# A change to a kernel

A Trainium2 kernel in raw Bass. Each change is traced through the code before it is run; then its result is given, and at the end why.

## The inputs

From the reference program:

~~~python
kernel_name = 'mk_conv_preact_d4_conv_nchw16_e4bbe3'
~~~

The reference program's inputs, by name, type and shape:

~~~text
x: float32 [16, 16, 256, 256]
L0_conv_weight: float32 [16, 16, 3, 3]
L1_conv_W1: float32 [4, 1, 3, 3]
L1_conv_b1: float32 [4]
L1_conv_Wred: float32 [1, 4, 1, 1]
L1_conv_bred: float32 [1]
L1_conv_Wspan: float32 [9, 1, 1, 1]
L1_conv_bspan: float32 [9]
L1_conv_W2: float32 [16, 64, 3, 3]
L1_conv_b2: float32 [16]
L1_conv_Weca: float32 [3]
L2_conv_w: float32 [16]
L2_conv_b: float32 [1]
~~~

## The kernel

This version passes the check below. Parts that the changes do not touch are left out, as marked.

~~~python
from contextlib import ExitStack
import concourse.bass as bass
from concourse import mybir
IMAGES, CHANNELS, SIDE = 16, 16, 256
FEATURES = 4
BLOCK = 8
BLOCKS = SIDE // BLOCK
HALF = BLOCKS // 2
STEPS = HALF // 2
PAD = SIDE + 2
PIXELS = SIDE * SIDE
PAIRS = BLOCKS // 2
P = 128
GROUPS = 4
ROW_N = CHANNELS * PAD
ROW_F = FEATURES * CHANNELS * PAD
ROWS_S = SIDE + 2
MISH_TOP = 20.0
XSLOTS = 3
def build(nc, x, consts, n_scr, f_scr, s_scr, out):
    f32 = mybir.dt.float32
    ALU = mybir.AluOpType
    ACT = mybir.ActivationFunctionType
    AX = mybir.AxisListType
    ctx = ExitStack()
    with ctx:
        def sb(name, shape):
            return ctx.enter_context(nc.sbuf_tensor(name, shape, f32))
# ... lines 29 to 41 stand in the diff
        junk = [t[:, a, at + SIDE * k:at + SIDE * (k + 1)] for t, at, n in ((mt, 0, 4), (qt, 0, 4), (gt, BLOCK * PAD, 8))
                for a in range(2) for k in range(n)]
        ct = sb("ct", [P, 512])
        ft = sb("ft", [P, 4, GROUPS, PAD])
        ti = sb("ti", [P, 2, GROUPS, PAD])
        w0 = sb("w0", [P, 4, P])
        w0s = sb("w0s", [P, 4, P])
# ... lines 49 to 52 left out
        wl = sb("wl", [P, P])
        wls = sb("wls", [P, P])
        avg = sb("avg", [P, 5, P])
        ident = sb("ident", [P, P])
        bcol = sb("bcol", [P, 3])
        zero = sb("zero", [P, 129])
        expo = sb("expo", [P, 2])
        bnx, bn1, bn3 = (sb(n, [P, PAIRS, 6]) for n in ("bnx", "bn1", "bn3"))
        mvh, gsh, tvh = sb("mvh", [P, 2]), sb("gsh", [P, 4]), sb("tvh", [P, 4])
        mvt, gst, tvt = sb("mvt", [P, 2]), sb("gst", [P, 4]), sb("tvt", [P, 4])
        rs = [sb(f"rs{k}", [P, 2]) for k in range(4)]
        nb0 = sb("nb0", [P, 1])
        sv_new, sv_mid, sv = sb("sv_new", [P, 4]), sb("sv_mid", [P, 4]), sb("sv", [P, 4])
        msum = sb("msum", [P, PAIRS])
        gsum = sb("gsum", [P, PAIRS])
        pooled = sb("pooled", [P, 2])
        gexp = sb("gexp", [P, 1])
        gate = sb("gate", [P, 1])
        ad = sb("ad", [P, 2])
        ab = sb("ab", [P, 2])
        nb2 = sb("nb2", [P, 1])
# ... lines 74 to 78 left out
        inv = sb("inv", [P, 1])
        binv = sb("binv", [P, 1])
        cst = sb("cst", [P, 1])
        vs = sb("vs", [P, SIDE])
        half_sum = sb("half_sum", [P, SIDE])
        dots = sb("dots", [P, BLOCKS])
        osc = sb("osc", [P, BLOCKS])
# ... lines 86 to 94 stand in the diff
        stat_ready, group_ready, var_ready, rstd_ready = (
            [sem(f"{n}_{k}") for k in range(4)] for n in ("stat_ready", "group_ready", "var_ready", "rstd_ready"))
        w0_ready, bias0_ready = sem("w0_ready"), sem("bias0_ready")
        l0_summed, l0_used = sem("l0_summed"), sem("l0_used")
        n_coef, n_made = sem("n_coef"), sem("n_made")
        n_stored = [sem("n_stored_even"), sem("n_stored_odd")]
        SIDES = ("top", "bottom")
        r_loaded = [sem(f"r_{s}_loaded") for s in SIDES]
        f_summed = [sem(f"f_{s}_summed") for s in SIDES]
        f_clamped = [sem(f"f_{s}_clamped") for s in SIDES]
        f_step = sem("f_step")
        f_gate = [sem(f"f_{s}_gate") for s in SIDES]
        f_made = [sem(f"f_{s}_made") for s in SIDES]
        f_stored = [[sem(f"f_{s}_stored_{p}") for p in range(2)] for s in SIDES]
        q_summed, q_made = sem("q_summed"), sem("q_made")
        g_loaded = [sem("g_even_loaded"), sem("g_odd_loaded")]
        ab_summed, ab_mult, ti_made = sem("ab_summed"), sem("ab_mult"), sem("ti_made")
        ti_stored = [sem("ti_even_stored"), sem("ti_odd_stored")]
        e_loaded = [sem("e_even_loaded"), sem("e_odd_loaded")]
        c_summed, c_clamped, c_step, c_gate, c_used = sem("c_summed"), sem("c_clamped"), sem("c_step"), sem("c_gate"), sem("c_used")
        pool_ready, logit_ready, gexp_ready = sem("pool_ready"), sem("logit_ready"), sem("gexp_ready")
        wl_ready, bias2_ready = sem("wl_ready"), sem("bias2_ready")
        z_summed, z_used = sem("z_summed"), sem("z_used")
        ext_ready, ext_turned, ext_wide, lim_ready = sem("ext_ready"), sem("ext_turned"), sem("ext_wide"), sem("lim_ready")
        coef2_ready, y_summed, y_used, y_added = sem("coef2_ready"), sem("y_summed"), sem("y_used"), sem("y_added")
        x2_made, leaky_made = sem("x2_made"), sem("leaky_made")
# ... lines 121 to 127 left out
        CHAIN = (7, 27)
        MADE = 5
        def hold(eng, name, on, value):
            eng.wait_ge(on, value)
            eng.sem_inc(passed[name], 1)
# ... lines 133 to 162 left out
        def blocks(img, b, n):
            return xt[:, bass.ds((img % XSLOTS) * BLOCKS + b, n), 1:SIDE + 1]
        block = ctx.enter_context(nc.Block())
        @block.sync
        def _(sp):
            loads = [(w0[:, :, :], consts["w0"]), (w1[0:121, :], consts["w1"]), (wq[:, :], consts["wq"]),
                     (wab[0:120, :, :], consts["wab"]), (w2[:, :, :], consts["w2"]),
                     (wl[:, :], consts["wl"]), (avg[:, :, :], consts["avg"]), (ident[:, :], consts["ident"]),
# ... lines 171 to 180 stand in the diff
                for dx in range(3):
                    up, down = 32 * dx, 32 * dx + 16
                    last, first, cols = xt[112:128, :, :], xt[0:16, :, :], slice(dx, dx + SIDE)
                    if half == 0:
                        parts = [(up, 1, last, b0, HALF - 1), (up, 0, last, wrap, 1), (down, 0, first, b0 + 1, HALF)]
                    else:
                        parts = [(up, 0, last, b0 - 1, HALF), (down, 0, first, b0 + 1, HALF - 1), (down, HALF - 1, first, wrap, 1)]
                    for at, b, rows, src, n_blocks in parts:
                        sp.dma_start(halo[half][at:at + 16, b:b + n_blocks, :],
                                     rows[:, bass.ds(src, n_blocks), cols]).then_inc(halo_loaded[half], 16)
# ... lines 191 to 195 left out
            def store_bottom(i, h, u):
# ... lines 197 to 199 left out
                sp.dma_start(rows[:, 15 * PAD:16 * PAD], ft[0:32, 2 * u + 1, 0, :]).then_inc(f_stored[1][u], 16)
                sp.dma_start(rows[:, 0:3 * PAD], ft[0:32, 2 * u + 1, 1:4, :].rearrange("p g w -> p (g w)")).then_inc(f_stored[1][u], 16)
# ... lines 202 to 208 left out
            def load_e(c, h, u, buffers):
                hold(sp, "sync", c_summed, c * PAIRS + h * 2 + u + 2 - len(buffers))
                src = s_scr[bass.ds((c % 2) * ROWS_S + (h * 2 + u) * 2 * BLOCK, 18), :].rearrange("(m r) (c w) -> (r c) m w", r=2, w=PAD)
                sp.dma_start(buffers[u % len(buffers)], src).then_inc(e_loaded[u], 16)
            def phase_a(i, c, n):
                if c is not None:
                    for u in range(2):
                        hold(sp, "sync", f_stored[1][u], (c + 1) * STEPS * 48 + 16)
                        hold(sp, "sync", ti_stored[u], (c + 1) * STEPS * 16 + 16)
                def step(h, u, first, last):
# ... lines 219 to 226 stand in the diff
                            load_e(c, h, u, e_one)
# ... lines 228 to 240 stand in the diff
                    for k in range(4):
                        hold(sp, "sync", n_made, n * 6 + (2, 4, 5, 6)[k])
                        sp.dma_start(n_scr[8 * BLOCK * k + 1:8 * BLOCK * (k + 1) + 1, :]
                                     .rearrange("(b r) (c w) -> (r c) b w", r=BLOCK, c=CHANNELS),
                                     n_stage[:, k % 2, 0:8, :]).then_inc(n_stored[k % 2], 16)
                if t is not None:
                    for half in range(2):
                        hold(sp, "sync", out_made[half], (t + 1) * HALF)
# ... lines 249 to 255 stand in the diff
                sp.dma_start(scr[row, :].rearrange("(p w) -> p w", w=129), zero[0:rows, :]).then_inc(borders_in, 16)
            hold(sp, "sync", borders_in, 128)
            hold(sp, "sync", x_wrapped, 2)
            load_halo(0, 0)
            load_halo(0, 1)
            rounds(phase_a, phase_b, sp)
            hold(sp, "sync", out_stored, IMAGES * 128 + 16)
        @block.gpsimd
        def _(pool):
# ... lines 265 to 271 left out
            def rstd(img, k, src):
                hold(pool, "gpsimd", var_ready[k], img + 1)
                nc.gpsimd.tensor_tensor(rs[k][:, :], src[:, 2:4], expo[:, :], ALU.pow).then_inc(rstd_ready[k], 1)
            def load_r(i, h, u, half):
                hold(pool, "gpsimd", f_summed[half], i * HALF + h * 2 + u + 1)
                src = n_scr[bass.ds((h * 2 + u + half * HALF) * BLOCK, BLOCK + 2), :]
# ... lines 278 to 280 left out
            def load_g(i, h, u, last):
                hold(pool, "gpsimd", f_stored[0][u], (i * STEPS + h + 1) * 16 + 16)
                if u == 0:
                    hold(pool, "gpsimd", f_stored[0][1], (i * STEPS + h + 1) * 16 + 16)
                elif not last:
                    hold(pool, "gpsimd", f_stored[0][0], (i * STEPS + h + 2) * 16 + 16)
                hold(pool, "gpsimd", ab_summed, (i * HALF + h * 2 + u) * 2 + 2)
                src = f_scr[bass.ds((h * 2 + u) * BLOCK, BLOCK + 2), :]
                pool.dma_start(gt[0:120, u, 0:ROW_N - 2],
# ... lines 290 to 295 stand in the diff
                def step(h, u, first, last):
                    if not last:
                        load_r(i, h, u, 0)
# ... lines 299 to 309 stand in the diff
            pe.wait_ge(consts_in, 144)
            pe.wait_ge(const_made, MADE)
            def group_stats(img, k, small, mv, mats):
                pe.wait_ge(stat_ready[k], img + 1)
                for m, mat in enumerate(mats):
                    last = nc.tensor.matmul(small[:, 2 * m:2 * m + 2], avg[:, mat, :], mv[:, :], start=True, stop=True)
                last.then_inc(group_ready[k], 1)
            def conv1(i, h, u, half):
                pe.wait_ge(r_loaded[half], (i * HALF + h * 2 + u + 1) * 16)
                pe.wait_ge(f_made[half], i * HALF + h * 2 + u + 1)
# ... lines 320 to 322 left out
                last.then_inc(f_summed[half], 1)
            def reduce(i, h, u, g):
                pe.wait_ge(f_made[1], i * HALF + h * 2 + u + 2)
                pe.wait_ge(q_made, (i * HALF + h * 2 + u) * 2 + g + 1)
                nc.tensor.matmul(psum[:, 4, :], wq[:, :], ft[:, 2 * u + 1, 2 * g:2 * g + 2, 1:SIDE + 1],
                                 start=True, stop=True).then_inc(q_summed, 1)
            def spans(i, h, u, g):
                pe.wait_ge(g_loaded[u], (i * STEPS + h + 1) * 16)
                pe.wait_ge(ti_made, (i * HALF + h * 2 + u) * 2 + g + 1)
                for k in range(2):
                    for pl in range(4):
                        rhs = gt[0:120, u, :].rearrange("p (c w) -> p c w", w=PAD)[:, 4 * pl + 2 * g:4 * pl + 2 * g + 2, 0:SIDE]
                        last = nc.tensor.matmul(psum[32 * pl:32 * pl + 32, 5 + k, :], wab[0:120, k, :], rhs, start=True, stop=True)
                last.then_inc(ab_summed, 1)
            def conv2(c, h, u, buffers):
                pe.wait_ge(e_loaded[u], (c * STEPS + h + 1) * 16)
                pe.wait_ge(c_used, c * PAIRS + h * 2 + u + 1)
                for k in range(6):
                    for s in range(4):
# ... lines 342 to 347 stand in the diff
                    if i is not None:
                        if not last:
                            conv1(i, h, u, 0)
                            conv1(i, h, u, 1)
                        if lag:
                            reduce(i, *lag, 0)
                        if not first:
                            spans(i, h - 1, u, 0)
                    if c is not None and lag:
                        if first:
                            pe.wait_ge(coef3_ready, c + 1)
                        conv2(c, *lag, e_two if i is None else e_one)
                    if i is not None:
                        if lag:
# ... lines 362 to 384 stand in the diff
                for half in range(2):
                    with pe.Fori(0, 4) as m:
                        for u in range(2):
                            if n is not None:
                                q = m * 2 + u
                                pe.wait_ge(l0_used, n * PAIRS + 8 * half + q + 1)
                                for k in range(3):
# ... lines 392 to 395 left out
                            for v in range(2) if t is not None else ():
                                k = m * 4 + 2 * u + v
                                if half == 0:
                                    pe.wait_ge(z_used, (t * PAIRS + k) * 2 + 2)
                                else:
                                    pe.wait_ge(y_used, t * PAIRS + k + 1)
                                nc.tensor.matmul(psum[:, 2 + v, :], wls[:, :], blocks(t, 2 * k, 2),
                                                 start=True, stop=True).then_inc((z_summed, y_summed)[half], 1)
                    if half == 0 and t is not None:
                        pe.wait_ge(ext_ready, t + 1)
                        nc.tensor.transpose(small_t[0:2, 8:8 + P], ext[:, :], ident[:, :]).then_inc(ext_turned, 1)
                        pe.wait_ge(ext_wide, t + 1)
                        nc.tensor.matmul(small_t[:, 0:2], ext_r[:, :], ident[0:2, 0:2], start=True, stop=True).then_inc(lim_ready, 1)
                if n is not None:
                    group_stats(n, 1, small_h, mvh, (0,))
                if t is not None:
                    for k in range(PAIRS):
                        pe.wait_ge(y_added, t * PAIRS + k + 5)
                        last = nc.tensor.matmul(psum[:, 5, :], avg[:, 3, :], blocks(t, 2 * k, 2),
# ... lines 415 to 420 stand in the diff
            act.wait_ge(consts_in, 144)
            act.wait_ge(const_made, MADE)
            nc.scalar.preload_act_table_set("natural_log_exp_and_others")
            def mish_gate(buf, wait_on, wait_at, done, step_sem, at, total=None):
                act.wait_ge(wait_on, wait_at)
                nc.scalar.activation(buf, buf, ACT.Exp).then_inc(step_sem, 1)
# ... lines 427 to 429 left out
                nc.scalar.activation(buf, buf, ACT.Ln, bias=0.5, scale=0.5).then_inc(step_sem, 1)
                act.wait_ge(step_sem, at + 3)
                nc.scalar.activation(buf, buf, ACT.Exp, scale=-1.0, accum_out=total).then_inc(done, 1)
            def features(i, h, u, half):
                mish_gate(mt[:, half, :], f_clamped[half], i * HALF + h * 2 + u + 1, f_gate[half], f_step,
                          (i * HALF + h * 2 + u) * 6 + 3 * half)
            def reduced(i, h, u, g, old):
                act.wait_ge(q_summed, (i * HALF + h * 2 + u) * 2 + g + 4)
                if old:
                    act.wait_ge(ti_made, (i * HALF + h * 2 + u - 1) * 2 + 1)
# ... lines 440 to 449 stand in the diff
                        wrap(n)
                    lag = behind(i, h, u, first, last)
                    if i is not None and not last:
                        features(i, h, u, 0)
                    if i is not None and lag:
                        reduced(i, *lag, 0, not first)
                    if i is not None and not last:
                        features(i, h, u, 1)
                    if c is not None and lag:
                        at, tile = lag
                        mish_gate(ct[:, :], c_clamped, c * PAIRS + at * 2 + tile + 1, c_gate, c_step,
# ... lines 461 to 471 stand in the diff
                            k = m * 4 + u
                            act.wait_ge(y_summed, t * PAIRS + k + 1)
                            act.wait_ge(y_added, t * PAIRS + k + 1)
                            nc.scalar.activation(yt[:, u, :], psum[:, 2 + u % 2, :],
                                                 ACT.Identity, scale=inv[:, :], bias=binv[:, :]).then_inc(y_used, 1)
                            nc.scalar.activation(blocks(t, 2 * k, 2), blocks(t, 2 * k, 2),
                                                 ACT.Identity, scale=ad[:, 0:1], bias=cst[:, :]).then_inc(x2_made, 1)
                if n is not None:
                    act.wait_ge(n_coef, n + 1)
                    for k in range(4):
# ... lines 482 to 486 left out
                        nc.scalar.activation(n_stage[:, k % 2, 0:8, 1:SIDE + 1], blocks(n, 8 * k, 8),
                                             ACT.Identity, scale=sv_new[:, 2:3], bias=sv_new[:, 3:4]).then_inc(n_made, 1)
                if t is not None:
                    act.wait_ge(coef3_ready, t + 2)
                    for b in range(HALF, BLOCKS):
                        nc.scalar.activation(blocks(t, b, 1), blocks(t, b, 1), ACT.Identity,
                                             scale=osc[:, b:b + 1], bias=obi[:, b:b + 1]).then_inc(out_made[1], 1)
# ... lines 494 to 496 left out
        def _(dve):
# ... lines 498 to 502 left out
            linked = [0, 0]
            HEAD, TAIL = 0, 1
            def link(side, img, ins):
                linked[side] += 1
                ins.then_inc(chain[side], 1)
                hold(dve, "vector", chain[side], img * CHAIN[side] + linked[side])
# ... lines 509 to 512 left out
            def aggregate(side, img, done, bn, dst):
                hold(dve, "vector", done, (img + 1) * PAIRS)
                link(side, img, V.bn_aggr(dst, bn[:, :, :].rearrange("p a b -> p (a b)")))
            def group_rstd(side, img, k, sets):
                small, gs, tv = ((small_h, gsh, tvh), (small_t, gst, tvt))[side]
                dve.wait_ge(group_ready[k], img + 1)
                link(side, img, V.tensor_copy(gs[:, 0:2 * sets], small[:, 0:2 * sets]))
                for s in range(sets):
                    last = V.scalar_tensor_tensor(out=tv[:, s:s + 1], in0=gs[:, 2 * s:2 * s + 1], scalar=gs[:, 2 * s:2 * s + 1],
                                                  in1=gs[:, 2 * s + 1:2 * s + 2], op0=ALU.mult, op1=ALU.subtract)
                link(side, img, last)
                V.tensor_scalar(tv[:, 2:2 + sets], tv[:, 0:sets], -1.0, 1e-5, ALU.mult, ALU.add).then_inc(var_ready[k], 1)
                dve.wait_ge(rstd_ready[k], img + 1)
            def clamp(i, h, u, half):
                dve.wait_ge(f_summed[half], i * HALF + h * 2 + u + 2)
                V.tensor_scalar(mt[:, half, :], psum[:, 2 * half:2 * half + 2, :].rearrange("p a b -> p (a b)"),
                                MISH_TOP, None, ALU.min).then_inc(f_clamped[half], 1)
            def features(i, h, u, half):
                dve.wait_ge(f_gate[half], i * HALF + h * 2 + u + 1)
                dve.wait_ge(f_stored[half][u], (i * STEPS + h) * (16, 48)[half] + 16)
                if half:
                    dve.wait_ge(q_summed, (i * HALF + h * 2 + u) * 2 + 1)
                for g in range(2):
                    last = V.scalar_tensor_tensor(
                        out=ft[:, 2 * u + half, 2 * g:2 * g + 2, 1:SIDE + 1],
                        in0=mt[:, half, 512 * g:512 * g + 512].rearrange("p (c w) -> p c w", w=SIDE), scalar=1.0,
                        in1=psum[:, 2 * half + g, :].rearrange("p (c w) -> p c w", w=SIDE),
                        op0=ALU.subtract, op1=ALU.mult, reverse0=True)
                last.then_inc(f_made[half], 1)
            def inverted(i, h, u, g):
                if g == 0:
                    dve.wait_ge(q_made, (i * HALF + h * 2 + u + 1) * 2 + 1)
                    dve.wait_ge(ti_stored[u], (i * STEPS + h) * 16 + 16)
                dve.wait_ge(ab_summed, (i * HALF + h * 2 + u) * 2 + g + 5)
                dst = ti[:, u, 2 * g:2 * g + 2, 1:SIDE + 1]
                V.tensor_tensor(dst, psum[:, 5, :].rearrange("p (c w) -> p c w", w=SIDE),
                                qt[:, u, 512 * g:512 * g + 512].rearrange("p (c w) -> p c w", w=SIDE),
# ... lines 550 to 555 stand in the diff
                    if i is not None and not last:
# ... lines 557 to 569 stand in the diff
                        V.tensor_scalar(ct[:, :], psum[:, 7, :], bcol[:, 2:3], MISH_TOP, ALU.add, ALU.min).then_inc(c_clamped, 1)
                    if i is not None and not last:
                        features(i, h, u, 1)
                    if i is not None and not first:
                        inverted(i, h - 1, u, 1)
                    if c is not None and lag:
                        dve.wait_ge(c_gate, c * PAIRS + at * 2 + tile + 1)
# ... lines 577 to 623 stand in the diff
                            q = m * 2 + (8 * half + u)
                            if n is not None:
                                dve.wait_ge(l0_summed, n * PAIRS + q + 1)
                                V.scalar_tensor_tensor(out=blocks(n, 2 * q, 2), in0=psum[:, u, :].rearrange("p (b w) -> p b w", w=SIDE),
                                                       scalar=nb0[:, :], in1=blocks(n, 2 * q, 2),
                                                       op0=ALU.add, op1=ALU.add).then_inc(l0_used, 1)
                            if t is not None and half == 0:
                                for v in range(2):
                                    k = m * 4 + 2 * u + v
                                    dve.wait_ge(z_summed, t * PAIRS + k + 1)
                                    V.tensor_reduce(mnmx[:, 0, bass.ds(k, 1)], psum[:, 2 + v, :], AX.X, ALU.max).then_inc(z_used, 1)
                                    V.tensor_reduce(mnmx[:, 1, bass.ds(k, 1)], psum[:, 2 + v, :], AX.X, ALU.min).then_inc(z_used, 1)
                            if t is not None and half == 1:
                                for v in range(2):
                                    k = m * 4 + 2 * u + v
                                    dve.wait_ge(y_used, t * PAIRS + k + 3)
                                    y = yt[:, 2 * u + v, :]
                                    V.scalar_tensor_tensor(out=y, in0=y, scalar=0.1, in1=y, op0=ALU.mult, op1=ALU.max).then_inc(leaky_made, 1)
                            if n is not None:
                                dve.wait_ge(l0_used, n * PAIRS + q + 3)
                                V.bn_stats(bn1[:, bass.ds(q, 1), :], blocks(n, 2 * q, 2)).then_inc(x1_stats, 1)
                            if t is not None and half == 1:
                                for v in range(2):
                                    k = m * 4 + 2 * u + v
                                    dve.wait_ge(x2_made, t * PAIRS + k + 1)
# ... lines 649 to 676 left out
                if n is not None:
# ... lines 678 to 681 left out
                    V.scalar_tensor_tensor(out=sv_new[:, 3:4], in0=gsh[:, 0:1], scalar=-1.0, in1=rs[1][:, 0:1],
                                           op0=ALU.mult, op1=ALU.mult).then_inc(n_coef, 1)
                if t is not None:
                    aggregate(TAIL, t, x3_stats, bn3, mvt[:, :])
                    V.scalar_tensor_tensor(out=mvt[:, 1:2], in0=mvt[:, 0:1], scalar=mvt[:, 0:1], in1=mvt[:, 1:2],
                                           op0=ALU.mult, op1=ALU.add).then_inc(stat_ready[3], 1)
# ... lines 688 to 695 left out
                    for b in range(BLOCKS):
                        last = V.scalar_tensor_tensor(out=junk[b].rearrange("p (b w) -> p b w", b=1), in0=blocks(t, b, 1), scalar=gm3[:, 0:1],
                                                      in1=vs[:, :].rearrange("p (b w) -> p b w", b=1), op0=ALU.add, op1=ALU.mult,
                                                      accum_out=dots[:, b:b + 1])
                    link(TAIL, t, last)
                    link(TAIL, t, V.tensor_scalar(dots[:, :], dots[:, :], 0.0, None, ALU.is_gt))
                    V.tensor_scalar(osc[:, :], dots[:, :], rs[3][:, 0:1], 1.0, ALU.mult, ALU.add)
                    V.tensor_scalar(obi[:, :], dots[:, :], gm3[:, 2:3], None, ALU.mult).then_inc(coef3_ready, 1)
                    hold(dve, "vector", coef3_ready, t + 2)
                    for b in range(HALF):
                        V.tensor_scalar(blocks(t, b, 1), blocks(t, b, 1), osc[:, b:b + 1], obi[:, b:b + 1],
# ... lines 707 to 715 stand in the diff
    c = {}
    w0 = np.zeros((P, 4, P), np.float32)
    w1 = np.zeros((121, P), np.float32)
    wq = np.zeros((P, P), np.float32)
    wab = np.zeros((120, 2, 32), np.float32)
    w2 = np.zeros((P, 6, 32), np.float32)
    for r in range(BLOCK):
# ... lines 723 to 749 left out
    avg = np.zeros((P, 5, P), np.float32)
    wl = np.zeros((P, P), np.float32)
# ... lines 752 to 769 left out
    bcol = np.zeros((P, 3), np.float32)
# ... lines 771 to 776 left out
def kernel(x, L0_conv_weight, L1_conv_W1, L1_conv_b1, L1_conv_Wred, L1_conv_bred, L1_conv_Wspan, L1_conv_bspan,
# ... lines 778 to 791 left out
    n_scr = nc.dram_tensor("normalised", [SIDE + 2, ROW_N], f32, kind="Internal").ap()
    f_scr = nc.dram_tensor("top_features", [SIDE // 2 + 2, ROW_F], f32, kind="Internal").ap()
    s_scr = nc.dram_tensor("shuffled", [2 * (SIDE + 2), ROW_F], f32, kind="Internal").ap()
# ... lines 795 to 798 left out
~~~

## The check

Each version is built for the chip and then run in the instruction-level simulator with its race detector on. The run must end, and the outputs must be finite and agree with the reference within bounds. A version can fail by a data race, a semaphore race, a deadlock, NaN or inf, wrong values, a read of memory that it has not written, or a refusal by the build. The simulator fills memory that was never written with NaN and refuses most reads of bytes that still belong to an earlier tile. The race detector takes semaphore waits and drains, with what follows from them, as order. Queue order serves between TensorE's matmuls and transposes, except in the row-tile case below; on another engine it does not order a compute instruction's write after an earlier compute instruction's read, whatever the distance. It also counts as data races, when nothing orders them, two engines on one PSUM bank and 32-partition quadrant, reads included; two matmuls from different row tiles of one tiling mode into one bank and quadrant; and two Pool instructions in which different Q7 cores both read or both write the same 16 partitions, the cores being counted from each operand's start partition. A wait on an engine's compute instruction covers its earlier compute instructions. Most reads of SBUF or PSUM bytes last written under another tensor's name are refused, padding included.

## Change 1, to the kernel above

~~~diff
--- before.py
+++ after.py
@@ -29,13 +29,14 @@
         def sem(name):
             return ctx.enter_context(nc.semaphore(name))
         xt = sb("xt", [P, XSLOTS * BLOCKS, PAD])
-        e_tile = sb("e_tile", [P, 9, PAD])
+        near = sb("near", [P, 17 * PAD])
+        e_tile = near[:, 0:9 * PAD].rearrange("p (t w) -> p t w", w=PAD)
+        rt = near[:, 9 * PAD:17 * PAD].rearrange("p (a w) -> p a w", a=2)
         gt = sb("gt", [P, 2, ROW_N])
-        halo = [gt[0:96, half, 0:HALF * SIDE].rearrange("p (b w) -> p b w", w=SIDE) for half in range(2)]
+        halo = [t[0:96, 0:HALF * SIDE].rearrange("p (b w) -> p b w", w=SIDE) for t in (gt[:, 0, :], near)]
         e_one = [e_tile[:, :, :]]
         e_two = [e_tile[:, :, :], gt[:, 0, 0:9 * PAD].rearrange("p (t w) -> p t w", w=PAD)]
         n_stage = gt[:, :, 0:BLOCK * PAD].rearrange("p a (b w) -> p a b w", w=PAD)
-        rt = sb("rt", [P, 2, GROUPS * PAD])
         mt = sb("mt", [P, 2, GROUPS * SIDE])
         yt = mt[:, :, :].rearrange("p a (b w) -> p (a b) w", w=512)
         qt = sb("qt", [P, 2, GROUPS * SIDE])
@@ -86,9 +87,10 @@
         obi = sb("obi", [P, BLOCKS])
         gm3 = sb("gm3", [P, 4])
         psum = ctx.enter_context(nc.psum_tensor("psum", [P, 8, 512], f32))
-        small_h, small_t = psum[:, 4, :], psum[:, 7, :]
+        small_h, small_t = psum[:, 1, :], psum[:, 7, :]
         consts_in, borders_in, const_made = sem("consts_in"), sem("borders_in"), sem("const_made")
-        x_loaded, x_wrapped = sem("x_loaded"), sem("x_wrapped")
+        x_loaded = [sem("x_even_loaded"), sem("x_odd_loaded")]
+        x_wrapped = sem("x_wrapped")
         halo_loaded = [sem("halo_top_loaded"), sem("halo_bottom_loaded")]
         chain = [sem("chain_head"), sem("chain_tail")]
         x_stats, x1_stats, x3_stats = sem("x_stats"), sem("x1_stats"), sem("x3_stats")
@@ -171,10 +173,15 @@
                      (bcol[:, :], consts["bcol"])]
             for dst, src in loads:
                 sp.dma_start(dst, src).then_inc(consts_in, 16)
-            def load_x(n):
-                for r in range(BLOCK):
-                    sp.dma_start(xt[16 * r:16 * r + 16, bass.ds((n % XSLOTS) * BLOCKS, BLOCKS), 1:SIDE + 1],
-                                 x[bass.ds(n, 1), :, r:SIDE:BLOCK, :].rearrange("a c b w -> (a c) b w")).then_inc(x_loaded, 16)
+            def load_x(n, h, u):
+                if not (isinstance(n, int) and n == 0 and h == 0):
+                    hold(sp, "sync", x_loaded[u], (n * STEPS + h) * 32)
+                for k in range(2):
+                    b = h * 4 + (2 * u + k)
+                    src = x[bass.ds(n, 1), :, bass.ds(b * BLOCK, BLOCK), :]
+                    sp.dma_start(xt[:, bass.ds((n % XSLOTS) * BLOCKS + b, 1), 1:SIDE + 1].rearrange("p b w -> p (b w)"),
+                                 bass.AP(src.tensor, src.offset, [[SIDE, BLOCK], [PIXELS, CHANNELS], [1, SIDE]])
+                                 ).then_inc(x_loaded[u], 16)
             def load_halo(n, half):
                 b0 = (n % XSLOTS) * BLOCKS + half * HALF
                 wrap = (n % XSLOTS) * BLOCKS + (1 - half) * (BLOCKS - 1)
@@ -219,8 +226,6 @@
                     if i is None:
                         load_e(c, h, u, e_two)
                         return
-                    if last and u == 0 and n is not None:
-                        hold(sp, "sync", x_wrapped, (n + 1) * 2)
                     if not last:
                         store_top(i, h, u)
                         if c is not None:
@@ -228,13 +233,18 @@
                         store_bottom(i, h, u)
                     if not first:
                         store_ti(i, h - 1, u)
-                    if last and n is not None:
-                        hold(sp, "sync", ab_summed, (i * HALF + HALF + u - 1) * 2 + 4)
-                        load_halo(n, u)
-                    if first and u == 0 and n is not None:
-                        if not isinstance(n, int):
+                    if last and u == 0 and n is not None:
+                        hold(sp, "sync", x_wrapped, (n + 1) * 2)
+                        hold(sp, "sync", f_summed[1], (i + 1) * HALF + 1)
+                        if c is not None:
+                            hold(sp, "sync", c_summed, (c + 1) * PAIRS + 1)
+                        load_halo(n, 1)
+                        hold(sp, "sync", ab_summed, (i * HALF + HALF - 1) * 2 + 4)
+                        load_halo(n, 0)
+                    if n is not None and not last:
+                        if first and u == 0 and not isinstance(n, int):
                             hold(sp, "sync", out_stored, (n - 2) * 128 + 16)
-                        load_x(n)
+                        load_x(n, h, u)
                 steps(step, i, sp)
             def phase_b(t, n):
                 if n is not None:
@@ -249,7 +259,8 @@
                     for r in range(BLOCK):
                         sp.dma_start(out[bass.ds(t, 1), :, r:SIDE:BLOCK, :].rearrange("a c b w -> (a c) b w"),
                                      xt[16 * r:16 * r + 16, bass.ds((t % XSLOTS) * BLOCKS, BLOCKS), 1:SIDE + 1]).then_inc(out_stored, 16)
-            load_x(0)
+            for k in range(PAIRS):
+                load_x(0, k // 2, k % 2)
             hold(sp, "sync", const_made, MADE)
             for scr, row, rows in ((n_scr, 0, ROW_N // 129), (n_scr, SIDE + 1, ROW_N // 129), (f_scr, 0, P), (f_scr, SIDE // 2 + 1, P),
                                    (s_scr, 0, P), (s_scr, SIDE + 1, P), (s_scr, ROWS_S, P), (s_scr, ROWS_S + SIDE + 1, P)):
@@ -290,6 +301,7 @@
                                bass.AP(src.tensor, src.offset, [[1, 3], [ROW_N, 40], [1, ROW_N - 2]])).then_inc(g_loaded[u], 16)
             def phase_a(i, c, n):
                 if i is None:
+                    prepare(c, n)
                     return
                 for k in range(2):
                     hold(pool, "gpsimd", n_stored[k], (i + 1) * 32)
@@ -299,11 +311,20 @@
                         load_r(i, h, u, 1)
                     if not first:
                         load_g(i, h - 1, u, last)
+                    if last and u == 1:
+                        prepare(c, n)
                 steps(step, i, pool)
+            def prepare(t, n):
+                if n is not None:
+                    rstd(n, 0, tvh)
+                if t is not None:
+                    rstd(t, 2, tvt)
             def phase_b(t, n):
-                for k, img, src in ((0, n, tvh), (2, t, tvt), (1, n, tvh), (3, t, tvt)):
-                    if img is not None:
-                        rstd(img, k, src)
+                if n is not None:
+                    rstd(n, 1, tvh)
+                if t is not None:
+                    rstd(t, 3, tvt)
+            prepare(None, 0)
             rounds(phase_a, phase_b, pool)
         @block.tensor
         def _(pe):
@@ -342,6 +363,20 @@
                         rhs = buffers[u % len(buffers)][:, s + k // 3:s + k // 3 + 5:4, k % 3:k % 3 + SIDE]
                         last = nc.tensor.matmul(psum[32 * s:32 * s + 32, 7, :], w2[:, k, :], rhs, start=(k == 0), stop=(k == 5))
                 last.then_inc(c_summed, 1)
+            def prepare(t, n):
+                if t is not None:
+                    pe.wait_ge(pool_ready, t + 1)
+                    nc.tensor.matmul(small_t[:, 0:1], avg[:, 4, :], pooled[:, 0:1], start=True, stop=True).then_inc(logit_ready, 1)
+                if n is not None:
+                    group_stats(n, 0, small_h, mvh, (0, 1))
+                    pe.wait_ge(w0_ready, (n + 1) * 4)
+                    for k in range(3):
+                        nc.tensor.matmul(small_h[:, 8:9], w0s[:, k, :], gsh[:, 0:1], start=(k == 0), stop=False)
+                    nc.tensor.matmul(small_h[:, 8:9], w0s[0:96, 3, :], gsh[0:96, 2:3], start=False, stop=True).then_inc(bias0_ready, 1)
+                if t is not None:
+                    group_stats(t, 2, small_t, mvt, (0,))
+                    pe.wait_ge(wl_ready, (t + 1) * 2)
+                    nc.tensor.matmul(small_t[:, 4:5], wl[:, :], ab[:, 1:2], start=True, stop=True).then_inc(bias2_ready, 1)
             def phase_a(i, c, n):
                 def step(h, u, first, last):
                     lag = behind(i, h, u, first, last)
@@ -362,23 +397,14 @@
                             reduce(i, *lag, 1)
                         if not first:
                             spans(i, h - 1, u, 1)
+                    if last and u == 0:
+                        prepare(c, n)
                 if i is None:
                     hold(pe, "tensor", coef3_ready, c + 1)
                 steps(step, i, pe)
+                if i is None:
+                    prepare(c, n)
             def phase_b(t, n):
-                if t is not None:
-                    pe.wait_ge(pool_ready, t + 1)
-                    nc.tensor.matmul(small_t[:, 0:1], avg[:, 4, :], pooled[:, 0:1], start=True, stop=True).then_inc(logit_ready, 1)
-                if n is not None:
-                    group_stats(n, 0, small_h, mvh, (0, 1))
-                    pe.wait_ge(w0_ready, (n + 1) * 4)
-                    for k in range(3):
-                        nc.tensor.matmul(small_h[:, 8:9], w0s[:, k, :], gsh[:, 0:1], start=(k == 0), stop=False)
-                    nc.tensor.matmul(small_h[:, 8:9], w0s[0:96, 3, :], gsh[0:96, 2:3], start=False, stop=True).then_inc(bias0_ready, 1)
-                if t is not None:
-                    group_stats(t, 2, small_t, mvt, (0,))
-                    pe.wait_ge(wl_ready, (t + 1) * 2)
-                    nc.tensor.matmul(small_t[:, 4:5], wl[:, :], ab[:, 1:2], start=True, stop=True).then_inc(bias2_ready, 1)
                 if n is not None:
                     for half in range(2):
                         hold(pe, "tensor", halo_loaded[half], (n + 1) * 144)
@@ -415,6 +441,7 @@
                                                 start=(k == 0), stop=(k == PAIRS - 1))
                     last.then_inc(swap_summed, 1)
                     group_stats(t, 3, small_t, mvt, (0, 2))
+            prepare(None, 0)
             rounds(phase_a, phase_b, pe)
         @block.scalar
         def _(act):
@@ -440,10 +467,15 @@
                 nc.scalar.activation(qt[:, u, g * 512:(g + 1) * 512], psum[:, 4, :], ACT.Relu,
                                      bias=bcol[:, 0:1]).then_inc(q_made, 1)
             def wrap(n):
-                act.wait_ge(x_loaded, (n + 1) * 128)
+                for u in range(2):
+                    act.wait_ge(x_loaded[u], (n + 1) * STEPS * 32)
                 b = bass.ds((n % XSLOTS) * BLOCKS, BLOCKS)
                 nc.scalar.activation(xt[:, b, 0:1], xt[:, b, SIDE:SIDE + 1], ACT.Copy).then_inc(x_wrapped, 1)
                 nc.scalar.activation(xt[:, b, SIDE + 1:SIDE + 2], xt[:, b, 1:2], ACT.Copy).then_inc(x_wrapped, 1)
+            def prepare(t, n):
+                if t is not None:
+                    act.wait_ge(logit_ready, t + 1)
+                    nc.scalar.activation(gexp[:, :], small_t[:, 0:1], ACT.Exp, scale=1.0 / PIXELS).then_inc(gexp_ready, 1)
             def phase_a(i, c, n):
                 def step(h, u, first, last):
                     if last and u == 0 and n is not None:
@@ -461,11 +493,13 @@
                                   (c * PAIRS + at * 2 + tile) * 3, total=gsum[:, bass.ds(at * 2 + tile, 1)])
                     if i is not None and lag:
                         reduced(i, *lag, 1, not first)
+                    if last and u == 0:
+                        prepare(c, n)
                 steps(step, i, act)
+                if i is None:
+                    prepare(c, n)
             def phase_b(t, n):
                 if t is not None:
-                    act.wait_ge(logit_ready, t + 1)
-                    nc.scalar.activation(gexp[:, :], small_t[:, 0:1], ACT.Exp, scale=1.0 / PIXELS).then_inc(gexp_ready, 1)
                     act.wait_ge(coef2_ready, t + 1)
                     with act.Fori(0, 4) as m:
                         for u in range(4):
@@ -550,6 +584,46 @@
                                 ALU.mult).then_inc(ab_mult, 1)
                 dve.wait_ge(ab_mult, (i * HALF + h * 2 + u) * 2 + g + 1)
                 V.tensor_tensor(dst, psum[:, 6, :].rearrange("p (c w) -> p c w", w=SIDE), dst, ALU.add).then_inc(ti_made, 1)
+            def prepare(t, n):
+                linked[HEAD] = linked[TAIL] = 0
+                if t is not None:
+                    link(TAIL, t, V.tensor_copy(sv[:, :], sv_mid[:, :]))
+                if not (isinstance(n, int) and n == 0) and not (isinstance(t, int) and t == IMAGES - 1):
+                    V.tensor_copy(sv_mid[:, :], sv_new[:, :])
+                if t is not None:
+                    dve.wait_ge(c_used, (t + 1) * PAIRS + 1)
+                    link(TAIL, t, V.reduce_sum(pooled[:, 0:1], msum[:, :], AX.X))
+                    link(TAIL, t, V.reduce_sum(pooled[:, 1:2], gsum[:, :], AX.X))
+                    link(TAIL, t, V.tensor_scalar(pooled[:, 1:2], pooled[:, 1:2], -float(PIXELS // BLOCK), bcol[:, 2:3], ALU.add, ALU.mult))
+                    V.tensor_scalar(pooled[:, 0:1], pooled[:, 0:1], pooled[:, 1:2], None, ALU.add).then_inc(pool_ready, 1)
+                if n is not None:
+                    aggregate(HEAD, n, x_stats, bnx, mvh[:, :])
+                    V.scalar_tensor_tensor(out=mvh[:, 1:2], in0=mvh[:, 0:1], scalar=mvh[:, 0:1], in1=mvh[:, 1:2],
+                                           op0=ALU.mult, op1=ALU.add).then_inc(stat_ready[0], 1)
+                    group_rstd(HEAD, n, 0, 2)
+                    for k in range(3):
+                        V.tensor_scalar(w0s[:, k, :], w0[:, k, :], rs[0][:, 0:1], None, ALU.mult).then_inc(w0_ready, 1)
+                    V.tensor_scalar(w0s[:, 3, :], w0[:, 3, :], rs[0][:, 1:2], None, ALU.mult).then_inc(w0_ready, 1)
+                if t is not None:
+                    dve.wait_ge(gexp_ready, t + 1)
+                    link(TAIL, t, V.tensor_scalar(gate[:, :], gexp[:, :], 1.0, None, ALU.add))
+                    link(TAIL, t, V.reciprocal(gate[:, :], gate[:, :]))
+                    V.tensor_scalar(ad[:, 0:1], gate[:, :], sv[:, 2:3], 1.0, ALU.mult, ALU.add)
+                    link(TAIL, t, V.tensor_scalar(ad[:, 1:2], gate[:, :], sv[:, 3:4], None, ALU.mult))
+                    V.tensor_scalar(mvt[:, 0:1], sv[:, 0:1], ad[:, 0:1], ad[:, 1:2], ALU.mult, ALU.add)
+                    link(TAIL, t, V.tensor_scalar(mvt[:, 1:2], sv[:, 1:2], ad[:, 0:1], ad[:, 0:1], ALU.mult, ALU.mult))
+                    V.scalar_tensor_tensor(out=mvt[:, 1:2], in0=mvt[:, 0:1], scalar=mvt[:, 0:1], in1=mvt[:, 1:2],
+                                           op0=ALU.mult, op1=ALU.add).then_inc(stat_ready[2], 1)
+                if n is not None:
+                    dve.wait_ge(bias0_ready, n + 1)
+                    link(HEAD, n, V.tensor_scalar(nb0[:, :], small_h[:, 8:9], -1.0, None, ALU.mult))
+                if t is not None:
+                    group_rstd(TAIL, t, 2, 1)
+                    link(TAIL, t, V.tensor_scalar(ab[:, 0:1], rs[2][:, 0:1], ad[:, 0:1], None, ALU.mult))
+                    V.tensor_scalar(ab[:, 1:2], ad[:, 1:2], gst[:, 0:1], rs[2][:, 0:1], ALU.subtract, ALU.mult).then_inc(wl_ready, 1)
+                    V.tensor_scalar(wls[:, :], wl[:, :], ab[:, 0:1], None, ALU.mult).then_inc(wl_ready, 1)
+                    dve.wait_ge(bias2_ready, t + 1)
+                    link(TAIL, t, V.tensor_scalar(nb2[:, :], small_t[:, 4:5], bcol[:, 1:2], None, ALU.add))
             def phase_a(i, c, n):
                 def step(h, u, first, last):
                     lag = behind(i, h, u, first, last)
@@ -557,13 +631,15 @@
                         clamp(i, h, u, 0)
                         clamp(i, h, u, 1)
                     if n is not None and not first:
-                        dve.wait_ge(x_loaded, (n + 1) * 128)
-                        k = (h - 1) * 2 + u
-                        V.bn_stats(bnx[:, bass.ds(k, 1), :], blocks(n, 2 * k, 2)).then_inc(x_stats, 1)
+                        pairs = () if last and u else (u, 1) if last else (u,)
+                        for p in pairs:
+                            dve.wait_ge(x_loaded[p], (n * STEPS + h) * 32)
+                            k = (h - 1) * 2 + p
+                            V.bn_stats(bnx[:, bass.ds(k, 1), :], blocks(n, 2 * k, 2)).then_inc(x_stats, 1)
+                    if i is not None and not last:
+                        features(i, h, u, 0)
                     if i is not None and not first:
                         inverted(i, h - 1, u, 0)
-                    if i is not None and not last:
-                        features(i, h, u, 0)
                     if c is not None and lag:
                         at, tile = lag
                         dve.wait_ge(c_summed, c * PAIRS + at * 2 + tile + 2)
@@ -577,47 +653,12 @@
                         V.scalar_tensor_tensor(out=ct[:, :], in0=ct[:, :], scalar=1.0, in1=psum[:, 7, :],
                                                op0=ALU.subtract, op1=ALU.mult,
                                                accum_out=msum[:, bass.ds(at * 2 + tile, 1)]).then_inc(c_used, 1)
+                    if last and u == 0:
+                        prepare(c, n)
                 steps(step, i, dve)
+                if i is None:
+                    prepare(c, n)
             def phase_b(t, n):
-                linked[HEAD] = linked[TAIL] = 0
-                if t is not None:
-                    link(TAIL, t, V.tensor_copy(sv[:, :], sv_mid[:, :]))
-                if not (isinstance(n, int) and n == 0) and not (isinstance(t, int) and t == IMAGES - 1):
-                    V.tensor_copy(sv_mid[:, :], sv_new[:, :])
-                if t is not None:
-                    dve.wait_ge(c_used, (t + 1) * PAIRS + 1)
-                    link(TAIL, t, V.reduce_sum(pooled[:, 0:1], msum[:, :], AX.X))
-                    link(TAIL, t, V.reduce_sum(pooled[:, 1:2], gsum[:, :], AX.X))
-                    link(TAIL, t, V.tensor_scalar(pooled[:, 1:2], pooled[:, 1:2], -float(PIXELS // BLOCK), bcol[:, 2:3], ALU.add, ALU.mult))
-                    V.tensor_scalar(pooled[:, 0:1], pooled[:, 0:1], pooled[:, 1:2], None, ALU.add).then_inc(pool_ready, 1)
-                if n is not None:
-                    aggregate(HEAD, n, x_stats, bnx, mvh[:, :])
-                    V.scalar_tensor_tensor(out=mvh[:, 1:2], in0=mvh[:, 0:1], scalar=mvh[:, 0:1], in1=mvh[:, 1:2],
-                                           op0=ALU.mult, op1=ALU.add).then_inc(stat_ready[0], 1)
-                    group_rstd(HEAD, n, 0, 2)
-                    for k in range(3):
-                        V.tensor_scalar(w0s[:, k, :], w0[:, k, :], rs[0][:, 0:1], None, ALU.mult).then_inc(w0_ready, 1)
-                    V.tensor_scalar(w0s[:, 3, :], w0[:, 3, :], rs[0][:, 1:2], None, ALU.mult).then_inc(w0_ready, 1)
-                if t is not None:
-                    dve.wait_ge(gexp_ready, t + 1)
-                    link(TAIL, t, V.tensor_scalar(gate[:, :], gexp[:, :], 1.0, None, ALU.add))
-                    link(TAIL, t, V.reciprocal(gate[:, :], gate[:, :]))
-                    V.tensor_scalar(ad[:, 0:1], gate[:, :], sv[:, 2:3], 1.0, ALU.mult, ALU.add)
-                    link(TAIL, t, V.tensor_scalar(ad[:, 1:2], gate[:, :], sv[:, 3:4], None, ALU.mult))
-                    V.tensor_scalar(mvt[:, 0:1], sv[:, 0:1], ad[:, 0:1], ad[:, 1:2], ALU.mult, ALU.add)
-                    link(TAIL, t, V.tensor_scalar(mvt[:, 1:2], sv[:, 1:2], ad[:, 0:1], ad[:, 0:1], ALU.mult, ALU.mult))
-                    V.scalar_tensor_tensor(out=mvt[:, 1:2], in0=mvt[:, 0:1], scalar=mvt[:, 0:1], in1=mvt[:, 1:2],
-                                           op0=ALU.mult, op1=ALU.add).then_inc(stat_ready[2], 1)
-                if n is not None:
-                    dve.wait_ge(bias0_ready, n + 1)
-                    link(HEAD, n, V.tensor_scalar(nb0[:, :], small_h[:, 8:9], -1.0, None, ALU.mult))
-                if t is not None:
-                    group_rstd(TAIL, t, 2, 1)
-                    link(TAIL, t, V.tensor_scalar(ab[:, 0:1], rs[2][:, 0:1], ad[:, 0:1], None, ALU.mult))
-                    V.tensor_scalar(ab[:, 1:2], ad[:, 1:2], gst[:, 0:1], rs[2][:, 0:1], ALU.subtract, ALU.mult).then_inc(wl_ready, 1)
-                    V.tensor_scalar(wls[:, :], wl[:, :], ab[:, 0:1], None, ALU.mult).then_inc(wl_ready, 1)
-                    dve.wait_ge(bias2_ready, t + 1)
-                    link(TAIL, t, V.tensor_scalar(nb2[:, :], small_t[:, 4:5], bcol[:, 1:2], None, ALU.add))
                 for half in range(2):
                     with dve.Fori(0, 4) as m:
                         for u in range(2):
@@ -707,9 +748,11 @@
                                         ALU.mult, ALU.add).then_inc(out_made[0], 1)
                 assert linked[HEAD] == (0 if n is None else CHAIN[HEAD]), linked
                 assert linked[TAIL] == (0 if t is None else CHAIN[TAIL]), linked
-            dve.wait_ge(x_loaded, 128)
+            for u in range(2):
+                dve.wait_ge(x_loaded[u], STEPS * 32)
             for k in range(PAIRS):
                 last = V.bn_stats(bnx[:, k, :], xt[:, 2 * k:2 * k + 2, 1:SIDE + 1]).then_inc(x_stats, 1)
+            prepare(None, 0)
             rounds(phase_a, phase_b, dve)
 def _weights(L0, W1, b1, Wred, bred, Wspan, bspan, W2, b2, Weca, w, b):
     import numpy as np
~~~

### Trace

1. Hunks in diff order.
- `near` [P, 17*258] replaces `e_tile` and `rt`; `halo[0]` is in `gt[:,0]`, `halo[1]` in `near`.
- `small_h` moves from PSUM bank 4 to bank 1; `x_loaded` becomes two semaphores.
- `load_x(n,h,u)` loads two blocks per step through a hand-made AP.
- Sync step: halo loads are regrouped under holds on `f_summed[1]`, `c_summed` and `ab_summed`.
- Start-up issues 16 `load_x(0, k // 2, k % 2)` calls.
- Pool, PE, ACT and DVE: the head of `phase_b` becomes `prepare(t,n)`, run at the last step, after the steps for `i is None`, and as `prepare(None, 0)` before `rounds` on Pool, PE and DVE.
- ACT `wrap` waits on both `x_loaded`; DVE `bn_stats` goes pair by pair; `features(…,0)` goes ahead of `inverted(…,0)`.

2. Space and shapes. 9*258 + 8*258 = 17*258 = 4386 elements, so the total is unchanged. `halo[1]` needs 16*256 = 4096 of 4386, and `halo[0]` 4096 of 4128. `rt` is [P, 2, 1032] as before. All three views of `near` carry one tensor name. The halos write partitions 0 to 95 only; `w1[0:121, :]` points to a constant row at partition 120, which they spare. This closes.

3. `load_x`. The source AP [[256,8],[65536,16],[1,256]] orders partitions as r*16+c, as the old loads did; the 128x256 count matches the destination. The 3x40 AP of `load_g` against 120 partitions has the same form. DRAM carries the extra dims, so the partition rule of the Trainium skill's SBUF page for dim 0 is kept.

4. `x_loaded` counts. Each call adds 32 to `x_loaded[u]`. `hold(sp, "sync", x_loaded[u], (n * STEPS + h) * 32)` keeps one pair in flight per semaphore: n=0,h=0 has no hold; h=1 waits 32; n=1,h=0 waits 256. DVE at step h waits `(n * STEPS + h) * 32`, so for h=1,u=0 pair 0 (blocks 0,1) has landed. At h=8,u=0 both pairs 14 and 15 are taken with 256 per image, and u=1 takes none. `wrap` waits (n+1)*256. The Trainium skill's DMA page warns about two DMAs sharing a semaphore; only full multiples of 32 are waited for, and sync issues no later pair on a semaphore before its hold for the earlier ones is met, so this closes.

5. Does `load_halo(n, 1)` overwrite `rt` or `e_tile` while PE reads? The credit of `f_summed` is 1 (`clamp` waits index+2). `f_summed[1] >= (i+1)*HALF+1` covers the last bottom conv1 and the top one before it on PE. `c_summed >= (c+1)*PAIRS+1` covers the last conv2, which runs on PE at (8,0), with its load issued at (7,1). `ab_summed >= (i*16+15)*2+4`, credit 4, covers spans of (7,0), the last reader of `gt[:,0]`. Closed.

6. Is the next `rt` load ordered after the halo reads? Pool holds `n_stored[k], (i + 1) * 32`; that store follows `n_made`, `n_coef`, `x1_stats`, `l0_used` and `l0_summed`. Sync holds `n_made` in `phase_b` before any later `load_e`. Closed.

7. Deadlock at the last step. At (8,0) PE, ACT and DVE finish their lagged work before `prepare`. Pool first does `load_g(7,1)`, needing `ab_summed` 15*2+2 locally, i.e. spans of index 13, and `f_stored[0]` for stores sync issued by (7,1). None needs `prepare`. PE `prepare` waits on DVE's `stat_ready[0]`, DVE on Pool's `rstd`, Pool on `var_ready`: a chain without a cycle.

8. Bank 7 in `prepare(t, …)`. The `pool_ready` wait follows `c_used`, so conv2's bank is free. The ACT read of `small_t[:, 0:1]` precedes `gexp_ready`, and `stat_ready[2]` follows on DVE, before the next PE write. Closed.

9. Bank 1, now `small_h`, first inside `prepare`. At (8,0) DVE `features(i,7,1,0)` has read banks 0 and 1 earlier on its queue; PE waits `stat_ready[0]`, a later DVE instruction. DVE's copy of `small_h[:, 0:4]` precedes `w0_ready`, which PE awaits before the bias matmuls. Closed.

10. Bank 1 after `prepare`. PE ends with the matmul into `small_h[:, 8:9]`, `.then_inc(bias0_ready, 1)`. DVE then waits `bias0_ready` and reads `small_h[:, 8:9]` into `nb0`. In `phase_b`, L0 results go to `psum[:, u, :]`, as DVE's `in0=psum[:, u, :]` shows; u=1 is bank 1. Does anything hold PE's q=1 matmul until the `nb0` read is done?
The printed gate is `pe.wait_ge(l0_used, n * PAIRS + 8 * half + q + 1)`. On DVE, `bn_stats` for q waits `l0_used` at n*16+q+3 when only q+1 uses of this image have been issued, so a start credit of 2 is required. At n=0 the q=0 wait is for 1 and the q=1 wait is for 2, both met by the credit with no L0 use done.

11. Other orders at n=0. PE also holds `halo_loaded[half]` at 144; sync's halo loads for image 0 follow `const_made`, `borders_in` and `x_wrapped`, none of which depends on `nb0`. `w0_ready` precedes `bias0_ready`. The `nb0` read signals only `chain[HEAD]`, through `link`, and DVE waits for that itself. The block of `prepare` that waits `wl_ready`, issued by DVE after `nb0`, is under `t is not None`; the prologue is `prepare(None, 0)`. Lines 392 to 395, the L0 matmuls, are left out; the printed gates show no such wait.

12. Later images. At n=1 with i=0, PE at (8,1) runs `spans(…, 1)`, whose `ti_made` wait needs DVE's `inverted(7,1,0)`, queued after `prepare`; that closes n=1. For t present, `wl_ready` closes it. In the old kernel bank 4 was not touched by L0, so only image 0 is exposed, and only by this move.

13. Consequence. At image 0 PE's `start` matmul to bank 1 and DVE's `nb0` read of bank 1, same quadrants, have no semaphore order. The Trainium skill's PSUM page says that a TensorE write and a VectorE read of one bank and quadrant at once collide; the write also replaces column 8. The race detector counts the pair whatever the timing.

14. Weighing. Loads, halo sharing and wait chains close. The one fault is the unordered bank 1 pair in the first image, met before any output. The forecast is a data race on PSUM bank 1, subject to the unseen L0 lines.

Verdict before the run: it fails with a data race (chance of passing: 10 in 100).

### Result

The version failed with a data race.

~~~text
PsumBankConflict: PSUM bank conflict (core 0): DVE READ(psum) and the earlier PE WRITE(psum) both use PSUM bank 1, partitions 0-31, and nothing orders them: the earlier instruction is PE instruction #14 and engine DVE is only synchronized with PE instructions through #6.
Prior Instruction I-2052 :  PE Matmult out=[dt.float32@psum_set+512:[[4096, 128], [1, 512]]] in=[dt.float32@gt_set:R[PE_tmp_2050][[8256, 96], [1, 512]], dt.float32@w0s_set+384:[[512, 96], [1, 128]]] start_tensor_calc=False stop_tensor_calc=True tile_size=(128, 128) tile_position=(0, 0)  update:S[l0_summed]++1
Current Instruction I-5697 : DVE TensorScalarPtr wait:S[bias0_ready]>=1 out=[dt.float32@nb0_set:[[1, 128], [1, 1]]] in=[dt.float32@psum_set+520:[[4096, 128], [1, 1]], -1] op0=AluOpType.mult reverse0=False op1=AluOpType.bypass reverse1=False apply_transpose=False is_tensor_scalar_addr=False is_scalar_tensor_tensor=False is_tensor_tensor_scan=False negate_second_output=False  update:S[chain_head]++1
~~~

## Trying a fix

Steps 9 to 13 found this: PE instruction #14 is the q=1 L0 matmul into `psum_set+512`, bank 1. The DVE read of `psum_set+520` into `nb0` is only synchronized with PE through #6. The repair must hold the L0 matmuls until link 4 on `chain[HEAD]`.

~~~diff
--- before.py
+++ after.py
@@ -408,4 +408,5 @@
                 if n is not None:
                     for half in range(2):
+                        hold(pe, "tensor", chain[0], n * CHAIN[0] + 4)
                         hold(pe, "tensor", halo_loaded[half], (n + 1) * 144)
                 for half in range(2):
~~~

Each image gives `chain[0]` seven links: `bn_aggr`, two in `group_rstd`, then the `nb0` read as the fourth. PE now waits for that read before any L0 matmul. DVE reaches it without phase B, so no cycle forms. Later links are ordered after the counted ones because `link` waits for each, so the new waiter brings no semaphore race. The main risk is a second fault that the first hid in the moved halos or `prepare`. Chance of passing: 73 in 100.

The patched version passed the check.

The run confirms that the wait orders the `nb0` read before the L0 matmuls and that nothing else fails; the patched version was not run on a chip. The patch cures the fault. It also holds q=0, which writes bank 0 only, so that overlap is given up. Its line stands inside `for half in range(2)`, so the second wait is redundant. "The repair must hold the L0 matmuls" is too wide: only the q=1 matmuls need it, since the later ones into bank 1 wait through `l0_used` for a DVE instruction after the read.

## Why change 1 failed

A read of a PSUM bank frees it for another engine's write only when that engine waits for the read or for something ordered after it. `bias0_ready` orders PE before DVE, not DVE before PE's next write, and a start credit on `l0_used` holds nothing back at the first two waits. Before the change the L0 results in banks 0 and 1 never met `small_h`, which lay in bank 4.

A chip would be exposed to harm (not run): the Trainium skill's PSUM page says that a TensorE write and a VectorE read on one bank and quadrant at once raise `PSUM_COLLISION`, and a late read would take L0 data from column 8.

The trace in hindsight. The forecast was right, and by the true cause. Step 10 decided it, and its recount holds. Step 11 left the L0 matmul lines open; the message settles that a write to bank 1 is unordered with the read. Step 2's constant row at partition 120 and step 5's placing of the last conv2 rest on left-out lines. Step 12's closing by `ti_made` assumes a starting credit of 1 that is not printed.

To carry over. When a small PSUM result moves into a bank that a later phase also writes, check that the writing engine waits for the last small read or for something ordered after it; a start credit on the later phase's semaphore can let its first writes through.
